# Peeling the tail of the steady loop and splitting the last batch into two halves across engines

A Trainium2 kernel in raw Bass, reviewed for correctness before it was run.

## The reference

~~~python
import numpy as np
import jax
import jax.numpy as jnp
def _softmax(x, axis=-1):
    return jax.nn.softmax(x, axis=axis)
def _gelu(x):
    return jax.nn.gelu(x, approximate=True)
def _silu(x):
    return jax.nn.silu(x)
def _sigmoid(x):
    return jax.nn.sigmoid(x)
def _layernorm(x, axis=-1, eps=1e-05):
    m = jnp.mean(x, axis=axis, keepdims=True)
    v = jnp.var(x, axis=axis, keepdims=True)
    return (x - m) / jnp.sqrt(v + eps)
def _scatter_add(tgt, idx, src, axis=0):
    return tgt.at[idx].add(src)
def _segment_sum(src, seg, n):
    return jax.ops.segment_sum(src, seg, n)
kernel_name = 'mk_adaln_ffn_d1_seqx_r8_f84b39'
def setup_inputs(seed: int=0):
    np.random.seed(seed)
    _w = jnp.asarray
    def _rec_inputs():
        import jax
        import jax.numpy as jnp
        _rk = jax.random.key(seed)
        x = -8.015e-05 + 0.9999 * jax.random.normal(jax.random.fold_in(_rk, 1), (16, 128, 256), jnp.float32)
        _lenS = 128 - jax.random.randint(jax.random.fold_in(_rk, 7), (16,), 0, max(1, 128 // 4) + 1, jnp.int32)
        _lenS2 = 128 - jax.random.randint(jax.random.fold_in(_rk, 8), (16,), 0, max(1, 128 // 4) + 1, jnp.int32)
        cond_1024 = 0.00191187 + 0.999416 * jax.random.normal(jax.random.fold_in(_rk, 11), (16, 128), jnp.float32)
        return (x, cond_1024)
    x, cond_1024 = _rec_inputs()
    def _L0_cond_setup():
        import jax, jax.numpy as jnp
        import numpy as np
        B, N, V_DIM, Q_DIM = (32, 100, 256, 128)
        key = jax.random.key(seed)
        k1, k2, k3, k4 = jax.random.split(key, 4)
        v = jax.random.normal(k1, (B, N, V_DIM), dtype=jnp.float32)
        q = jax.random.normal(k2, (B, Q_DIM), dtype=jnp.float32)
        W3 = jax.random.normal(k3, (Q_DIM, V_DIM), dtype=jnp.float32) * (1.0 / np.sqrt(Q_DIM))
        b3 = jnp.zeros((V_DIM,), dtype=jnp.float32)
        W2 = jax.random.normal(k4, (V_DIM, V_DIM), dtype=jnp.float32) * (1.0 / np.sqrt(V_DIM))
        b2 = jnp.zeros((V_DIM,), dtype=jnp.float32)
        return {'v': v, 'q': q, 'W3': W3, 'b3': b3, 'W2': W2, 'b2': b2}
    _L0_cond_all = _L0_cond_setup()
    _L0_cond_in = {k: v for k, v in _L0_cond_all.items() if k in ('W3', 'b3', 'W2', 'b2')}
    del _L0_cond_all
    def _L0_ffn_setup():
        import jax, jax.numpy as jnp
        import numpy as np
        EPS = 1e-05
        def _act_quant(x):
            scale = 127.0 / jnp.clip(jnp.max(jnp.abs(x), axis=-1, keepdims=True), EPS)
            return jnp.clip(jnp.round(x * scale), -128.0, 127.0) / scale
        def _weight_quant(w):
            scale = 1.0 / jnp.clip(jnp.mean(jnp.abs(w)), EPS)
            return jnp.clip(jnp.round(w * scale), -1.0, 1.0) / scale
        def _bitlinear(x, w):
            xq = x + jax.lax.stop_gradient(_act_quant(x) - x)
            wq = w + jax.lax.stop_gradient(_weight_quant(w) - w)
            return jnp.einsum('bsd,hd->bsh', xq, wq)
        key = jax.random.key(seed)
        k1, k2, k3 = jax.random.split(key, 3)
        B, S, D, H = (4, 512, 256, 1024)
        x = jax.random.normal(k1, (B, S, D), dtype=jnp.float32)
        w1 = jax.random.normal(k2, (H, D), dtype=jnp.float32) * (1.0 / np.sqrt(D))
        w2 = jax.random.normal(k3, (D, H), dtype=jnp.float32) * (1.0 / np.sqrt(H))
        return {'x': x, 'w1': w1, 'w2': w2}
    _L0_ffn_all = _L0_ffn_setup()
    _L0_ffn_in = {k: v for k, v in _L0_ffn_all.items() if k in ('w1', 'w2')}
    del _L0_ffn_all
    return {'x': x, 'cond_1024': cond_1024, 'L0_cond_W3': _L0_cond_in['W3'], 'L0_cond_b3': _L0_cond_in['b3'], 'L0_cond_W2': _L0_cond_in['W2'], 'L0_cond_b2': _L0_cond_in['b2'], 'L0_ffn_w1': _L0_ffn_in['w1'], 'L0_ffn_w2': _L0_ffn_in['w2']}
def reference(x, cond_1024, L0_cond_W3, L0_cond_b3, L0_cond_W2, L0_cond_b2, L0_ffn_w1, L0_ffn_w2):
    import jax
    import jax.numpy as jnp
    def _L0_cond_ref(v, q, W3, b3, W2, b2):
        import jax, jax.numpy as jnp
        import numpy as np
        B, N, V_DIM, Q_DIM = (32, 100, 256, 128)
        q_emb = jax.nn.relu(q @ W3 + b3)
        n = v.shape[1]
        v_sum = jnp.sum(v, axis=1, keepdims=True)
        x = (n * v + v_sum) * q_emb[:, None, :]
        return jax.nn.relu(x @ W2 + b2)
    def _L0_ffn_ref(x, w1, w2):
        import jax, jax.numpy as jnp
        import numpy as np
        EPS = 1e-05
        def _act_quant(x):
            scale = 127.0 / jnp.clip(jnp.max(jnp.abs(x), axis=-1, keepdims=True), EPS)
            return jnp.clip(jnp.round(x * scale), -128.0, 127.0) / scale
        def _weight_quant(w):
            scale = 1.0 / jnp.clip(jnp.mean(jnp.abs(w)), EPS)
            return jnp.clip(jnp.round(w * scale), -1.0, 1.0) / scale
        def _bitlinear(x, w):
            xq = x + jax.lax.stop_gradient(_act_quant(x) - x)
            wq = w + jax.lax.stop_gradient(_weight_quant(w) - w)
            return jnp.einsum('bsd,hd->bsh', xq, wq)
        h = _bitlinear(x, w1)
        h = jax.nn.gelu(h)
        return _bitlinear(h, w2)
    x = x + _L0_ffn_ref(_L0_cond_ref(x, cond_1024, L0_cond_W3, L0_cond_b3, L0_cond_W2, L0_cond_b2), L0_ffn_w1, L0_ffn_w2)
    return x
_drawn_inputs = setup_inputs
def setup_inputs(seed=0):
    import zlib
    import numpy as np
    out = dict(_drawn_inputs(seed))
    spreads = {'L0_cond_b3': (0.0, 0.1), 'L0_cond_b2': (0.0, 0.1)}
    factors = {}
    for name, (base, spread) in spreads.items():
        noise = np.random.default_rng([zlib.crc32(name.encode()), seed]).standard_normal(out[name].shape)
        drawn = base * np.exp(spread * noise) if base else spread * noise
        out[name] = jnp.asarray(drawn.astype(out[name].dtype))
    for name, factor in factors.items():
        out[name] = (out[name] * factor).astype(out[name].dtype)
    return out
~~~

## The kernel before

This version passed the check below.

~~~python
import concourse.bass as bass
from concourse import mybir
from contextlib import ExitStack
def adaln_bit_ffn_kernel(
    nc: bass.Bass,
    x: bass.AP,
    cond: bass.AP,
    cond_w3: bass.AP,
    cond_b3: bass.AP,
    cond_w2: bass.AP,
    cond_b2: bass.AP,
    ffn_w1: bass.AP,
    ffn_w2: bass.AP,
    out: bass.AP,
):
    fp32 = mybir.dt.float32
    bf16 = mybir.dt.bfloat16
    fp16 = mybir.dt.float16
    ALU = mybir.AluOpType
    ACT = mybir.ActivationFunctionType
    AX = mybir.AxisListType
    B, N, D = x.shape
    Q = cond.shape[1]
    H = ffn_w1.shape[0]
    P = 128
    C = D // P
    K = H // P
    KH = K // 2
    W = H * D
    EPS = 1e-5
    QMAX = 127.0
    Y_BASE = 128.0
    G_BASE = 1536.0
    W_BASE = 1.5 * 2.0 ** 23
    H_BANK = 512
    U = 2
    PAIRS = B // U
    Y_LAG, YT_LAG = 2, 4
    XT_SLOTS = 3
    G_LAG, O_LAG = 3, 4
    G_SLOTS, O_SLOTS = 4, 2
    B_PEEL = 4
    WARM_UP = 8
    X_LOADS = [(0, 2), (2, 4), (4, 6), (6, 8), (8, 12), (12, B)]
    ctx = ExitStack()
    with ctx:
        def sb(name, shape, dt):
            return ctx.enter_context(nc.sbuf_tensor(name, shape, dt))
        def sem(name):
            return ctx.enter_context(nc.semaphore(name))
        x_sb = sb("x_sb", [P, B, D], fp32)
        cond_sb = sb("cond_sb", [B + C, Q], fp32)
        condT = sb("condT", [Q, B + C], fp32)
        cw3 = sb("cw3", [Q, D], fp32)
        cw2 = sb("cw2", [P, C, D], fp32)
        cb2 = sb("cb2", [P, D], fp32)
        w1_f = sb("w1_f", [P, K * D], fp32)
        w2_f = sb("w2_f", [P, C * H], fp32)
        w1_q = sb("w1_q", [P, K, D], bf16)
        w2_q = sb("w2_q", [P, C, H], bf16)
        w1T = sb("w1T", [P, C, H], bf16)
        w2T = sb("w2T", [P, K, D], bf16)
        abs_scratch = sb("abs_scratch", [P, 2, K * D], fp32)
        ident = sb("ident", [P, P], fp32)
        ident_bf = sb("ident_bf", [P, P], bf16)
        ident_h = sb("ident_h", [P, P], fp16)
        ones = sb("ones", [P, P], fp32)
        minus_base = sb("minus_base", [P, 1], fp32)
        q = sb("q", [P, B, C], fp32)
        n_q = sb("n_q", [P, B, C], fp32)
        x_sum = sb("x_sum", [P, 2, U, C], fp32)
        x_sum_q = sb("x_sum_q", [P, 2, U, C], fp32)
        w_rows = sb("w_rows", [P, 2], fp32)
        w_mean = sb("w_mean", [P, 2], fp32)
        w_neg = sb("w_neg", [P, 2], fp32)
        w_inv = sb("w_inv", [P, 2], fp32)
        xxT = sb("xxT", [P, XT_SLOTS, U, C, N], fp32)
        y = sb("y", [P, 2, U, D], fp32)
        y_max = sb("y_max", [P, 2, U], fp32)
        y_step = sb("y_step", [P, B], fp32)
        y_inv = sb("y_inv", [P, 2, U], fp32)
        yq = sb("yq", [P, 2, U, D], bf16)
        yqT = sb("yqT", [P, C, B * N], bf16)
        h_scale = sb("h_scale", [P, B], fp32)
        g = sb("g", [P, G_SLOTS, H], fp32)
        g_max = sb("g_max", [P, G_SLOTS], fp32)
        g_step = sb("g_step", [P, G_SLOTS], fp32)
        g_inv = sb("g_inv", [P, G_SLOTS], fp32)
        o_scale = sb("o_scale", [P, B], fp32)
        gq = sb("gq", [P, G_SLOTS, H], fp16)
        gqT = sb("gqT", [P, G_SLOTS, K, N], bf16)
        banks = ctx.enter_context(nc.psum_tensor("banks", [P, 8, H_BANK], fp32))
        xT_ps = [banks[:, s, :].rearrange("p (u c n) -> p u c n", u=U, c=C) for s in (0, 1)]
        y_ps = [banks[:, s, :].rearrange("p (u d) -> p u d", u=U) for s in (2, 3)]
        yqT_ps = [banks[:, s, 0:U * D // 2].bitcast(bf16) for s in (4, 5)]
        w1T_ps = [banks[:, s, :].bitcast(bf16) for s in (6, 7)]
        w2T_ps = [banks[:, s, :].bitcast(bf16) for s in (2, 3)]
        small_ps = banks[:, 7, :]
        h_ps = [banks[:, 6:8, :], banks[:, 0:2, :]]
        gT_ps = [banks[:, s, :].bitcast(fp16) for s in (4, 5)]
        o_ps = [banks[:, s, 0:D] for s in (2, 3)]
        x_in = [sem(f"x_in{n}") for n in range(len(X_LOADS))]
        cond_in, cw3_in, cw2_in, cb2_in = (sem(n) for n in ("cond_in", "cw3_in", "cw2_in", "cb2_in"))
        w1_in, w2_in, stored = sem("w1_in"), sem("w2_in"), sem("stored")
        zeroed, ident_ok, ident16_ok, ones_ok = (sem(n) for n in ("zeroed", "ident_ok", "ident16_ok", "ones_ok"))
        condT_ps_ok, condT_ok, q_ps_ok, q_ok, n_q_ok = (
            sem(n) for n in ("condT_ps_ok", "condT_ok", "q_ps_ok", "q_ok", "n_q_ok"))
        w_rows_ok = [sem("w1_rows_ok"), sem("w2_rows_ok")]
        w_total_ok, w_mean_ok, w_inv_ok, w_clip_ok, w_based_ok = (
            sem(n) for n in ("w_total_ok", "w_mean_ok", "w_inv_ok", "w_clip_ok", "w_based_ok"))
        w_q_ok, wT_ps_ok, wT_act, wT_dve = (sem(n) for n in ("w_q_ok", "wT_ps_ok", "wT_act", "wT_dve"))
        xT_ps_ok, x_sum_ok, x_sum_q_ok, xxT_ok = (sem(n) for n in ("xT_ps_ok", "x_sum_ok", "x_sum_q_ok", "xxT_ok"))
        y_ps_ok, y_ok = sem("y_ps_ok"), sem("y_ok")
        y_step_ok, y_inv_ok, yq_ok, yqT_ps_ok, yqT_ok, h_scale_ok = (
            sem(n) for n in ("y_step_ok", "y_inv_ok", "yq_ok", "yqT_ps_ok", "yqT_ok", "h_scale_ok"))
        h_ok, g_ok, g_max_ok, g_step_ok, g_inv_ok, gq_ok = (
            sem(n) for n in ("h_ok", "g_ok", "g_max_ok", "g_step_ok", "g_inv_ok", "gq_ok"))
        gT_ps_ok, gqT_ok = sem("gT_ps_ok"), sem("gqT_ok")
        o_scale_ok, o_ps_ok, o_ok = sem("o_scale_ok"), sem("o_ps_ok"), sem("o_ok")
        waited = sem("waited")
        block = ctx.enter_context(nc.Block())
        def wait_apart(eng, s, value):
            eng.wait_ge(s, value)
            eng.sem_inc(waited, 1)
        def early(t, n):
            return isinstance(t, int) and t < n
        @block.sync
        def _(sp):
            def load_x(n):
                a, b = X_LOADS[n]
                sp.dma_start(x_sb[:, a:b, :], x[a:b].rearrange("b n d -> n b d")).then_inc(x_in[n], 16)
            load_x(0)
            sp.dma_start(cw3[:, :], cond_w3).then_inc(cw3_in, 16)
            load_x(1)
            load_x(2)
            load_x(3)
            sp.dma_start(w1_f[:, :].rearrange("p (k d) -> p k d", k=K),
                         ffn_w1.rearrange("(k p) d -> p k d", p=P)).then_inc(w1_in, 16)
            load_x(4)
            sp.dma_start(w2_f[:, :].rearrange("p (c h) -> p c h", c=C),
                         ffn_w2.rearrange("(c p) h -> p c h", p=P)).then_inc(w2_in, 16)
            load_x(5)
            with sp.Fori(0, B) as t:
                sp.wait_ge(o_ok, O_SLOTS + t + 1)
                sp.dma_start(out[bass.ds(t, 1)].rearrange("b n d -> n b d"),
                             x_sb[:, bass.ds(t, 1), :]).then_inc(stored, 16)
            sp.wait_ge(stored, 16 * B)
        @block.gpsimd
        def _(pool):
            nc.gpsimd.memset(ident[:, :], 0.0).then_inc(zeroed, 1)
            pool.wait_ge(zeroed, 1)
            nc.gpsimd.affine_select(out=ident[:, :], in_=ident[:, :], compare_op=ALU.not_equal, fill=1.0,
                                    base=0, pattern=[[-1, P]], channel_multiplier=1).then_inc(ident_ok, 1)
            def y_integers(p):
                pool.wait_ge(y_inv_ok, p + 1)
                if p >= 2:
                    pool.wait_ge(yqT_ps_ok, p - 1)
                for u in range(U):
                    last = nc.gpsimd.tensor_scalar(yq[:, p % 2, u, :], y[:, p % 2, u, :], y_inv[:, p % 2, u:u + 1],
                                                   Y_BASE, ALU.mult, ALU.add)
                last.then_inc(yq_ok, 1)
            def w_based(n, w_f):
                pool.wait_ge(w_clip_ok, n + 1)
                nc.gpsimd.tensor_scalar(w_f[:, :], w_f[:, :], w_inv[:, n:n + 1], W_BASE,
                                        ALU.mult, ALU.add).then_inc(w_based_ok, 1)
            def w_integers(n, w_f, w_q):
                pool.wait_ge(w_based_ok, n + 1)
                nc.gpsimd.tensor_scalar(w_q, w_f[:, :], -W_BASE, 1.0, ALU.add, ALU.mult).then_inc(w_q_ok, 1)
            def g_integers(t, s):
                pool.wait_ge(g_inv_ok, t + 1)
                if not early(t, G_SLOTS):
                    wait_apart(pool, gT_ps_ok, t + 1 - G_SLOTS)
                nc.gpsimd.tensor_scalar(gq[:, s, :], g[:, s, :], g_inv[:, s:s + 1], G_BASE,
                                        ALU.mult, ALU.add).then_inc(gq_ok, 1)
            y_integers(0)
            y_integers(1)
            w_based(0, w1_f)
            y_integers(2)
            w_integers(0, w1_f, w1_q[:, :, :].rearrange("p k d -> p (k d)"))
            y_integers(3)
            w_based(1, w2_f)
            y_integers(4)
            w_integers(1, w2_f, w2_q[:, :, :].rearrange("p c h -> p (c h)"))
            y_integers(5)
            y_integers(6)
            g_integers(0, 0)
            y_integers(7)
            for t in range(1, B_PEEL):
                g_integers(t, t)
            with pool.Fori(B_PEEL, B - 3, G_SLOTS) as i:
                for u in range(G_SLOTS):
                    g_integers(i + u, u)
        @block.scalar
        def _(act):
            act.dma_start(cond_sb[0:B, :], cond).then_inc(cond_in, 16)
            act.dma_start(cond_sb[B:B + C, :], cond_b3.rearrange("(c d) -> c d", c=C)).then_inc(cond_in, 16)
            act.dma_start(cw2[:, :, :], cond_w2.rearrange("(c p) e -> p c e", p=P)).then_inc(cw2_in, 16)
            act.dma_start(cb2[:, :], cond_b2.rearrange("(o e) -> o e", o=1).broadcast_to([P, D])).then_inc(cb2_in, 16)
            nc.scalar.preload_act_table(ACT.Gelu_apprx_tanh)
            def scaled_x(p):
                act.wait_ge(x_sum_q_ok, p + 1)
                if p == 0:
                    act.wait_ge(n_q_ok, 1)
                if p >= XT_SLOTS:
                    act.wait_ge(y_ps_ok, p + 1 - XT_SLOTS)
                for u in range(U):
                    for c in range(C):
                        last = nc.scalar.activation(xxT[:, p % XT_SLOTS, u, c, :], xT_ps[p % 2][:, u, c, :], ACT.Identity,
                                                    scale=n_q[:, U * p + u, c:c + 1], bias=x_sum_q[:, p % 2, u, c:c + 1])
                    last.then_inc(xxT_ok, 1)
            def turned_y(p):
                act.wait_ge(yqT_ps_ok, p + 1)
                nc.scalar.activation(
                    yqT[:, :, U * p * N:U * (p + 1) * N].rearrange("p c (u n) -> p u c n", u=U),
                    yqT_ps[p % 2].rearrange("p (u c n) -> p u c n", u=U, c=C),
                    ACT.Relu, bias=minus_base[:, :]).then_inc(yqT_ok, 1)
            def w_abs(n, w_f, w_in):
                act.wait_ge(w_in, 16)
                nc.scalar.activation(abs_scratch[:, n, :], w_f[:, :], ACT.Abs,
                                     accum_out=w_rows[:, n:n + 1]).then_inc(w_rows_ok[n], 1)
            def w_turned(n, wT_part, wT_ps):
                act.wait_ge(wT_ps_ok, n + 1)
                nc.scalar.copy(wT_part, wT_ps[0]).then_inc(wT_act, 1)
            for j in range(PAIRS):
                if j == 3:
                    w_abs(0, w1_f, w1_in)
                if j == PAIRS - 1:
                    w_turned(0, w1T[:, 0, :], w1T_ps)
                scaled_x(j)
                if j == 4:
                    w_abs(1, w2_f, w2_in)
                if j >= YT_LAG:
                    turned_y(j - YT_LAG)
            def gelu(t, s):
                act.wait_ge(h_ok, t + 1)
                if not early(t, G_SLOTS):
                    act.wait_ge(gq_ok, t + 1 - G_SLOTS)
                nc.scalar.activation(g[:, s, :], h_ps[s % 2].rearrange("p b n -> p (b n)"), ACT.Gelu_apprx_tanh,
                                     scale=h_scale[:, bass.ds(t, 1)]).then_inc(g_ok, 1)
            def turned_g(t, s):
                act.wait_ge(gT_ps_ok, t + 1)
                nc.scalar.activation(gqT[:, s, :, :].rearrange("p k n -> p (k n)"), gT_ps[s % 2], ACT.Copy,
                                     bias=-G_BASE).then_inc(gqT_ok, 1)
            act.wait_ge(h_scale_ok, 1)
            gelu(0, 0)
            turned_y(PAIRS - 4)
            gelu(1, 1)
            turned_y(PAIRS - 3)
            turned_y(PAIRS - 2)
            gelu(2, 2)
            w_turned(1, w2T[:, 0:KH, :].rearrange("p k d -> p (k d)"), w2T_ps)
            turned_y(PAIRS - 1)
            turned_g(0, 0)
            gelu(3, 3)
            act.wait_ge(h_scale_ok, 2)
            with act.Fori(B_PEEL, B - 3, G_SLOTS) as i:
                for u in range(G_SLOTS):
                    turned_g(i + u - G_LAG, (u - G_LAG) % G_SLOTS)
                    gelu(i + u, u)
            for i in range(B, B + G_LAG):
                turned_g(i - G_LAG, (i - G_LAG) % G_SLOTS)
        @block.vector
        def _(dve):
            nc.vector.memset(ones[:, :], 1.0).then_inc(ones_ok, 1)
            nc.vector.memset(minus_base[:, :], -Y_BASE)
            dve.wait_ge(ident_ok, 1)
            nc.vector.tensor_copy(ident_bf[:, :], ident[:, :]).then_inc(ident16_ok, 1)
            nc.vector.tensor_copy(ident_h[:, :], ident[:, :]).then_inc(ident16_ok, 1)
            def sums_of_x(p):
                dve.wait_ge(xT_ps_ok, p + 1)
                if p >= 2:
                    dve.wait_ge(x_sum_q_ok, p - 1)
                nc.vector.tensor_reduce(x_sum[:, p % 2], xT_ps[p % 2], AX.X, ALU.add).then_inc(x_sum_ok, 1)
            def sums_times_q(p):
                dve.wait_ge(x_sum_ok, p + 1)
                if p >= 2:
                    dve.wait_ge(xxT_ok, U * (p - 1))
                nc.vector.tensor_tensor(out=x_sum_q[:, p % 2], in0=x_sum[:, p % 2], in1=q[:, U * p:U * (p + 1), :],
                                        op=ALU.mult).then_inc(x_sum_q_ok, 1)
            dve.wait_ge(condT_ps_ok, 1)
            nc.vector.tensor_copy(condT[:, :], small_ps[:, 0:B + C]).then_inc(condT_ok, 1)
            sums_of_x(0)
            dve.wait_ge(condT_ok, 1)
            dve.wait_ge(q_ps_ok, 1)
            for c in range(C):
                nc.vector.tensor_scalar(q[:, :, c], small_ps[:, (c + 2) * B:(c + 3) * B], condT[:, B + c:B + c + 1], 0.0,
                                        ALU.add, ALU.max).then_inc(q_ok, 1)
            dve.wait_ge(q_ok, C)
            nc.vector.tensor_scalar(n_q[:, :, :], q[:, :, :], float(N), None, ALU.mult).then_inc(n_q_ok, 1)
            sums_times_q(0)
            def y_and_scale(p):
                s = p % 2
                dve.wait_ge(y_ps_ok, p + 1)
                if p >= 2:
                    dve.wait_ge(yq_ok, p - 1)
                for u in range(U):
                    nc.vector.tensor_tensor_reduce(out=y[:, s, u, :], in0=y_ps[s][:, u, :], in1=cb2[:, :], scale=1.0,
                                                   scalar=EPS, op0=ALU.add, op1=ALU.max,
                                                   accum_out=y_max[:, s, u:u + 1]).then_inc(y_ok, 1)
                dve.wait_ge(y_ok, U * (p + 1))
                nc.vector.tensor_scalar(y_step[:, U * p:U * (p + 1)], y_max[:, s, :], 1.0 / QMAX, None,
                                        ALU.mult).then_inc(y_step_ok, 1)
                dve.wait_ge(y_step_ok, p + 1)
                nc.vector.reciprocal(y_inv[:, s, :], y_step[:, U * p:U * (p + 1)]).then_inc(y_inv_ok, 1)
            def w_scale_and_clip(n, w_f):
                dve.wait_ge(w_total_ok, n + 1)
                nc.vector.tensor_scalar(w_mean[:, n:n + 1], small_ps[:, 4 * B + n:4 * B + n + 1], 1.0 / W, EPS,
                                        ALU.mult, ALU.max).then_inc(w_mean_ok, 1)
                dve.wait_ge(w_mean_ok, n + 1)
                nc.vector.tensor_scalar(w_neg[:, n:n + 1], w_mean[:, n:n + 1], -1.0, None, ALU.mult)
                nc.vector.reciprocal(w_inv[:, n:n + 1], w_mean[:, n:n + 1]).then_inc(w_inv_ok, 1)
                dve.wait_ge(w_inv_ok, n + 1)
                nc.vector.tensor_scalar(w_f[:, :], w_f[:, :], w_mean[:, n:n + 1], w_neg[:, n:n + 1],
                                        ALU.min, ALU.max).then_inc(w_clip_ok, 1)
            def w_turned(n, wT_part, wT_ps):
                dve.wait_ge(wT_ps_ok, n + 1)
                nc.vector.tensor_copy(wT_part, wT_ps[1]).then_inc(wT_dve, 1)
            def scale_of_h(a, b):
                dve.wait_ge(y_step_ok, b)
                nc.vector.tensor_scalar(h_scale[:, U * a:U * b], y_step[:, U * a:U * b], w_mean[:, 0:1], None,
                                        ALU.mult).then_inc(h_scale_ok, 1)
            dve.sem_inc(o_ok, O_SLOTS)
            for j in range(1, PAIRS):
                if j == PAIRS - 1:
                    w_turned(0, w1T[:, 1, :], w1T_ps)
                sums_of_x(j)
                sums_times_q(j)
                if j == 4:
                    w_scale_and_clip(0, w1_f)
                if j == 6:
                    w_scale_and_clip(1, w2_f)
                if j == PAIRS - 1:
                    scale_of_h(0, PAIRS - 3)
                if j == Y_LAG:
                    dve.wait_ge(cb2_in, 16)
                if j >= Y_LAG:
                    y_and_scale(j - Y_LAG)
            def g_largest(t, s):
                dve.wait_ge(g_ok, t + 1)
                nc.vector.tensor_reduce(g_max[:, s:s + 1], g[:, s, :], AX.X, ALU.max,
                                        apply_absolute_value=True).then_inc(g_max_ok, 1)
            def g_scale(t, s):
                dve.wait_ge(g_max_ok, t + 1)
                nc.vector.tensor_scalar(g_step[:, s:s + 1], g_max[:, s:s + 1], EPS, 1.0 / QMAX,
                                        ALU.max, ALU.mult).then_inc(g_step_ok, 1)
                dve.wait_ge(g_step_ok, t + 1)
                nc.vector.reciprocal(g_inv[:, s:s + 1], g_step[:, s:s + 1]).then_inc(g_inv_ok, 1)
                nc.vector.tensor_scalar(o_scale[:, bass.ds(t, 1)], g_step[:, s:s + 1], w_mean[:, 1:2], None,
                                        ALU.mult).then_inc(o_scale_ok, 1)
            def output(t, s):
                dve.wait_ge(o_ps_ok, t + 1)
                dve.wait_ge(o_scale_ok, t + 1)
                x_t = x_sb[:, bass.ds(t, 1), :].rearrange("p b d -> p (b d)")
                nc.vector.scalar_tensor_tensor(out=x_t, in0=o_ps[s % O_SLOTS], scalar=o_scale[:, bass.ds(t, 1)],
                                               in1=x_t, op0=ALU.mult, op1=ALU.add).then_inc(o_ok, 1)
            y_and_scale(PAIRS - 2)
            for i in range(B_PEEL):
                g_largest(i, i)
                g_scale(i, i)
                if i == 0:
                    y_and_scale(PAIRS - 1)
                    scale_of_h(PAIRS - 3, PAIRS)
                if i == 1:
                    w_turned(1, w2T[:, KH:K, :].rearrange("p k d -> p (k d)"), w2T_ps)
            with dve.Fori(B_PEEL, B - 3, G_SLOTS) as i:
                for u in range(G_SLOTS):
                    g_largest(i + u, u)
                    output(i + u - O_LAG, u)
                    g_scale(i + u, u)
            for i in range(B, B + O_LAG):
                output(i - O_LAG, i % G_SLOTS)
        @block.tensor
        def _(pe):
            def turn_x(p):
                for n, (a, b) in enumerate(X_LOADS):
                    if a == U * p:
                        pe.wait_ge(x_in[n], 16)
                if p >= 2:
                    pe.wait_ge(xxT_ok, U * (p - 1))
                for u in range(U):
                    for c in range(C):
                        last = nc.tensor.transpose(xT_ps[p % 2][:, u, c, :], x_sb[:, U * p + u, c * P:(c + 1) * P],
                                                   ident[:, :])
                last.then_inc(xT_ps_ok, 1)
            def y_product(p):
                if p >= 2:
                    pe.wait_ge(y_ok, U * (p - 1))
                for u in range(U):
                    pe.wait_ge(xxT_ok, U * p + u + 1)
                    for c in range(C):
                        last = nc.tensor.matmul(y_ps[p % 2][:, u, :], xxT[:, p % XT_SLOTS, u, c, :], cw2[:, c, :],
                                                start=c == 0, stop=c == C - 1)
                last.then_inc(y_ps_ok, 1)
            def turn_y(p):
                pe.wait_ge(yq_ok, p + 1)
                if p >= 2:
                    pe.wait_ge(yqT_ok, p - 1)
                for u in range(U):
                    for c in range(C):
                        at = (u * C + c) * N
                        last = nc.tensor.transpose(yqT_ps[p % 2][:, at:at + N], yq[:, p % 2, u, c * P:(c + 1) * P],
                                                   ident_bf[:, :])
                last.then_inc(yqT_ps_ok, 1)
            def w_total(n):
                pe.wait_ge(w_rows_ok[n], 1)
                if n == 0:
                    pe.wait_ge(q_ok, C)
                if n == 1:
                    pe.wait_ge(w_mean_ok, 1)
                nc.tensor.matmul(small_ps[:, 4 * B + n:4 * B + n + 1], ones[:, :], w_rows[:, n:n + 1],
                                 start=True, stop=True).then_inc(w_total_ok, 1)
            def turn_w1():
                pe.wait_ge(w_q_ok, 1)
                pe.wait_ge(w_mean_ok, 2)
                for c in range(C):
                    for k in range(K):
                        last = nc.tensor.transpose(w1T_ps[c][:, k * P:(k + 1) * P], w1_q[:, k, c * P:(c + 1) * P],
                                                   ident_bf[:, :])
                last.then_inc(wT_ps_ok, 1)
            def turn_w2():
                pe.wait_ge(w_q_ok, 2)
                pe.wait_ge(y_ok, B)
                for k in range(K):
                    for c in range(C):
                        at = (k % KH) * D + c * P
                        last = nc.tensor.transpose(w2T_ps[k // KH][:, at:at + P], w2_q[:, c, k * P:(k + 1) * P],
                                                   ident_bf[:, :])
                last.then_inc(wT_ps_ok, 1)
            def turn_cond():
                pe.wait_ge(cond_in, 32)
                nc.tensor.transpose(small_ps[:, 0:B + C], cond_sb[:, :], ident[0:B + C, 0:B + C]).then_inc(condT_ps_ok, 1)
            def q_product():
                pe.wait_ge(condT_ok, 1)
                pe.wait_ge(cw3_in, 16)
                for c in range(C):
                    at = (c + 2) * B
                    last = nc.tensor.matmul(small_ps[:, at:at + B], cw3[:, c * P:(c + 1) * P], condT[:, 0:B],
                                            start=True, stop=True)
                last.then_inc(q_ps_ok, 1)
            pe.wait_ge(ones_ok, 1)
            for _ in range(WARM_UP):
                nc.tensor.matmul(banks[:, 6, 0:P], ones[:, :], ones[:, :], start=True, stop=True)
            pe.wait_ge(ident_ok, 1)
            turn_cond()
            turn_x(0)
            q_product()
            turn_x(1)
            pe.wait_ge(ident16_ok, 2)
            pe.wait_ge(cw2_in, 16)
            for j in range(2, PAIRS):
                turn_x(j)
                if j == 4:
                    w_total(0)
                if j == 6:
                    w_total(1)
                if j == PAIRS - 1:
                    turn_w1()
                y_product(j - Y_LAG)
                if j >= YT_LAG:
                    turn_y(j - YT_LAG)
            def h_product(t, s):
                if not early(t, 2):
                    pe.wait_ge(g_ok, t - 1)
                for c in range(C):
                    for n in range(H // H_BANK):
                        last = nc.tensor.matmul(h_ps[s % 2][:, n, :], yqT[:, c, bass.ds(t * N, N)],
                                                w1T[:, c, n * H_BANK:(n + 1) * H_BANK], start=c == 0, stop=c == C - 1)
                last.then_inc(h_ok, 1)
            def turn_g(t, s):
                pe.wait_ge(gq_ok, t + 1)
                for k in range(K):
                    last = nc.tensor.transpose(gT_ps[s % 2][:, k * N:(k + 1) * N], gq[:, s, k * P:(k + 1) * P],
                                               ident_h[:, :])
                last.then_inc(gT_ps_ok, 1)
            def o_product(t, s):
                pe.wait_ge(gqT_ok, t + 1)
                pe.wait_ge(o_ok, t + 1)
                for k in range(K):
                    last = nc.tensor.matmul(o_ps[s % O_SLOTS], gqT[:, s, k, :], w2T[:, k, :],
                                            start=k == 0, stop=k == K - 1)
                last.then_inc(o_ps_ok, 1)
            pe.wait_ge(wT_act, 1)
            pe.wait_ge(wT_dve, 1)
            h_product(0, 0)
            y_product(PAIRS - 2)
            turn_y(PAIRS - 4)
            pe.wait_ge(xxT_ok, B)
            h_product(1, 1)
            y_product(PAIRS - 1)
            turn_y(PAIRS - 3)
            turn_y(PAIRS - 2)
            h_product(2, 2)
            turn_w2()
            turn_y(PAIRS - 1)
            pe.wait_ge(yqT_ok, PAIRS - 1)
            turn_g(0, 0)
            h_product(3, 3)
            pe.wait_ge(yqT_ok, PAIRS)
            pe.wait_ge(wT_act, 2)
            pe.wait_ge(wT_dve, 2)
            with pe.Fori(B_PEEL, B - 3, G_SLOTS) as i:
                for u in range(G_SLOTS):
                    turn_g(i + u - G_LAG, (u - G_LAG) % G_SLOTS)
                    h_product(i + u, u)
                    o_product(i + u - O_LAG, (u - O_LAG) % G_SLOTS)
            for i in range(B, B + O_LAG):
                if i - G_LAG < B:
                    turn_g(i - G_LAG, (i - G_LAG) % G_SLOTS)
                o_product(i - O_LAG, (i - O_LAG) % G_SLOTS)
_INS = ['x', 'cond_1024', 'L0_cond_W3', 'L0_cond_b3', 'L0_cond_W2', 'L0_cond_b2', 'L0_ffn_w1', 'L0_ffn_w2']
_OUT = ((16, 128, 256), 'float32')
def kernel(**inputs):
    import numpy as _np
    import concourse.bacc as _bacc
    from concourse import mybir as _mybir
    from concourse.bass_utils import run_bass_kernel_spmd as _run
    nc = _bacc.Bacc("TRN2", target_bir_lowering=False, num_devices=1)
    arrays, args = {}, []
    for name in _INS:
        a = _np.ascontiguousarray(inputs[name])
        arrays[f"in_{name}_dram"] = a
        args.append(nc.dram_tensor(f"in_{name}_dram", a.shape, _mybir.dt.from_np(a.dtype), kind="ExternalInput").ap())
    shape, dtype = _OUT
    args.append(nc.dram_tensor("out_dram", shape, _mybir.dt.from_np(_np.dtype(dtype)), kind="ExternalOutput").ap())
    adaln_bit_ffn_kernel(nc, *args)
    r = _run(nc, [arrays], core_ids=[0])
    return r.results[0]["out_dram"]
~~~

## The change

The steady loops of all four compute engines now stop one trip earlier. Batches 12 to 14 are unrolled, and batch 15 is handled in two halves of 512 hidden columns to shorten the dependency chain at the end. The first half of the last h product is released to the activation before the second half is finished. Quantisation of the last batch is shared by VectorE and GpSimd, and evacuation of its transposes by ScalarE and VectorE, so the final output product can start on the first four K tiles early.

~~~diff
--- before.py
+++ after.py
@@ -25,8 +25,9 @@
     P = 128
     C = D // P
     K = H // P
     KH = K // 2
+    HH = H // 2
     W = H * D
     EPS = 1e-5
     QMAX = 127.0
     Y_BASE = 128.0
@@ -39,8 +40,9 @@
     XT_SLOTS = 3
     G_LAG, O_LAG = 3, 4
     G_SLOTS, O_SLOTS = 4, 2
     B_PEEL = 4
+    LAST = (B - 1) % G_SLOTS
     WARM_UP = 8
     X_LOADS = [(0, 2), (2, 4), (4, 6), (6, 8), (8, 12), (12, B)]
     ctx = ExitStack()
     with ctx:
@@ -87,8 +89,9 @@
         g_step = sb("g_step", [P, G_SLOTS], fp32)
         g_inv = sb("g_inv", [P, G_SLOTS], fp32)
         o_scale = sb("o_scale", [P, B], fp32)
         gq = sb("gq", [P, G_SLOTS, H], fp16)
+        half_max = sb("half_max", [P, 2], fp32)
         gqT = sb("gqT", [P, G_SLOTS, K, N], bf16)
         banks = ctx.enter_context(nc.psum_tensor("banks", [P, 8, H_BANK], fp32))
         xT_ps = [banks[:, s, :].rearrange("p (u c n) -> p u c n", u=U, c=C) for s in (0, 1)]
         y_ps = [banks[:, s, :].rearrange("p (u d) -> p u d", u=U) for s in (2, 3)]
@@ -115,8 +118,10 @@
             sem(n) for n in ("y_step_ok", "y_inv_ok", "yq_ok", "yqT_ps_ok", "yqT_ok", "h_scale_ok"))
         h_ok, g_ok, g_max_ok, g_step_ok, g_inv_ok, gq_ok = (
             sem(n) for n in ("h_ok", "g_ok", "g_max_ok", "g_step_ok", "g_inv_ok", "gq_ok"))
         gT_ps_ok, gqT_ok = sem("gT_ps_ok"), sem("gqT_ok")
+        h_half_ok, g_half_ok, half_max_ok, gq_half_ok, gT_half_ok, gqT_half_ok = (
+            sem(n) for n in ("h_half_ok", "g_half_ok", "half_max_ok", "gq_half_ok", "gT_half_ok", "gqT_half_ok"))
         o_scale_ok, o_ps_ok, o_ok = sem("o_scale_ok"), sem("o_ps_ok"), sem("o_ok")
         waited = sem("waited")
         block = ctx.enter_context(nc.Block())
         def wait_apart(eng, s, value):
@@ -186,11 +191,17 @@
             g_integers(0, 0)
             y_integers(7)
             for t in range(1, B_PEEL):
                 g_integers(t, t)
-            with pool.Fori(B_PEEL, B - 3, G_SLOTS) as i:
+            with pool.Fori(B_PEEL, B - B_PEEL - 3, G_SLOTS) as i:
                 for u in range(G_SLOTS):
                     g_integers(i + u, u)
+            for t in range(B - B_PEEL, B - 1):
+                g_integers(t, t % G_SLOTS)
+            pool.wait_ge(g_inv_ok, B)
+            pool.wait_ge(gT_ps_ok, B - G_SLOTS)
+            nc.gpsimd.tensor_scalar(gq[:, LAST, HH:H], g[:, LAST, HH:H], g_inv[:, LAST:LAST + 1], G_BASE,
+                                    ALU.mult, ALU.add).then_inc(gq_ok, 1)
         @block.scalar
         def _(act):
             act.dma_start(cond_sb[0:B, :], cond).then_inc(cond_in, 16)
             act.dma_start(cond_sb[B:B + C, :], cond_b3.rearrange("(c d) -> c d", c=C)).then_inc(cond_in, 16)
@@ -252,14 +263,28 @@
             turned_y(PAIRS - 1)
             turned_g(0, 0)
             gelu(3, 3)
             act.wait_ge(h_scale_ok, 2)
-            with act.Fori(B_PEEL, B - 3, G_SLOTS) as i:
+            with act.Fori(B_PEEL, B - B_PEEL - 3, G_SLOTS) as i:
                 for u in range(G_SLOTS):
                     turned_g(i + u - G_LAG, (u - G_LAG) % G_SLOTS)
                     gelu(i + u, u)
-            for i in range(B, B + G_LAG):
+            for i in range(B - B_PEEL, B - 1):
                 turned_g(i - G_LAG, (i - G_LAG) % G_SLOTS)
+                gelu(i, i % G_SLOTS)
+            turned_g(B - 1 - G_LAG, (B - 1 - G_LAG) % G_SLOTS)
+            act.wait_ge(h_half_ok, 1)
+            act.wait_ge(gq_ok, B - G_SLOTS)
+            nc.scalar.activation(g[:, LAST, 0:HH], h_ps[LAST % 2][:, 0, :], ACT.Gelu_apprx_tanh,
+                                 scale=h_scale[:, B - 1:B]).then_inc(g_half_ok, 1)
+            act.wait_ge(h_ok, B)
+            nc.scalar.activation(g[:, LAST, HH:H], h_ps[LAST % 2][:, 1, :], ACT.Gelu_apprx_tanh,
+                                 scale=h_scale[:, B - 1:B]).then_inc(g_ok, 1)
+            for t in range(B - G_LAG, B - 1):
+                turned_g(t, t % G_SLOTS)
+            act.wait_ge(gT_half_ok, 1)
+            nc.scalar.activation(gqT[:, LAST, 0:KH, :].rearrange("p k n -> p (k n)"), gT_ps[1][:, 0:HH], ACT.Copy,
+                                 bias=-G_BASE).then_inc(gqT_half_ok, 1)
         @block.vector
         def _(dve):
             nc.vector.memset(ones[:, :], 1.0).then_inc(ones_ok, 1)
             nc.vector.memset(minus_base[:, :], -Y_BASE)
@@ -361,15 +386,38 @@
                     y_and_scale(PAIRS - 1)
                     scale_of_h(PAIRS - 3, PAIRS)
                 if i == 1:
                     w_turned(1, w2T[:, KH:K, :].rearrange("p k d -> p (k d)"), w2T_ps)
-            with dve.Fori(B_PEEL, B - 3, G_SLOTS) as i:
+            with dve.Fori(B_PEEL, B - B_PEEL - 3, G_SLOTS) as i:
                 for u in range(G_SLOTS):
                     g_largest(i + u, u)
                     output(i + u - O_LAG, u)
                     g_scale(i + u, u)
-            for i in range(B, B + O_LAG):
+            for i in range(B - B_PEEL, B - 1):
+                g_largest(i, i % G_SLOTS)
                 output(i - O_LAG, i % G_SLOTS)
+                g_scale(i, i % G_SLOTS)
+            dve.wait_ge(g_half_ok, 1)
+            nc.vector.tensor_reduce(half_max[:, 0:1], g[:, LAST, 0:HH], AX.X, ALU.max,
+                                    apply_absolute_value=True).then_inc(half_max_ok, 1)
+            dve.wait_ge(g_ok, B)
+            nc.vector.tensor_reduce(half_max[:, 1:2], g[:, LAST, HH:H], AX.X, ALU.max,
+                                    apply_absolute_value=True).then_inc(half_max_ok, 1)
+            dve.wait_ge(half_max_ok, 2)
+            nc.vector.tensor_tensor(out=g_max[:, LAST:LAST + 1], in0=half_max[:, 0:1], in1=half_max[:, 1:2],
+                                    op=ALU.max).then_inc(g_max_ok, 1)
+            g_scale(B - 1, LAST)
+            dve.wait_ge(g_inv_ok, B)
+            dve.wait_ge(gT_ps_ok, B - G_SLOTS)
+            nc.vector.tensor_scalar(gq[:, LAST, 0:HH], g[:, LAST, 0:HH], g_inv[:, LAST:LAST + 1], G_BASE,
+                                    ALU.mult, ALU.add).then_inc(gq_half_ok, 1)
+            for t in range(B - O_LAG - 1, B - 2):
+                output(t, t % G_SLOTS)
+            dve.wait_ge(gT_ps_ok, B)
+            nc.vector.tensor_scalar(gqT[:, LAST, KH:K, :].rearrange("p k n -> p (k n)"), gT_ps[0][:, 0:HH], -G_BASE,
+                                    None, ALU.add).then_inc(gqT_ok, 1)
+            for t in range(B - 2, B):
+                output(t, t % G_SLOTS)
         @block.tensor
         def _(pe):
             def turn_x(p):
                 for n, (a, b) in enumerate(X_LOADS):
@@ -497,17 +545,46 @@
             h_product(3, 3)
             pe.wait_ge(yqT_ok, PAIRS)
             pe.wait_ge(wT_act, 2)
             pe.wait_ge(wT_dve, 2)
-            with pe.Fori(B_PEEL, B - 3, G_SLOTS) as i:
+            with pe.Fori(B_PEEL, B - B_PEEL - 3, G_SLOTS) as i:
                 for u in range(G_SLOTS):
                     turn_g(i + u - G_LAG, (u - G_LAG) % G_SLOTS)
                     h_product(i + u, u)
                     o_product(i + u - O_LAG, (u - O_LAG) % G_SLOTS)
-            for i in range(B, B + O_LAG):
-                if i - G_LAG < B:
-                    turn_g(i - G_LAG, (i - G_LAG) % G_SLOTS)
+            for i in range(B - B_PEEL, B - 1):
+                turn_g(i - G_LAG, (i - G_LAG) % G_SLOTS)
+                h_product(i, i % G_SLOTS)
                 o_product(i - O_LAG, (i - O_LAG) % G_SLOTS)
+            turn_g(B - 1 - G_LAG, (B - 1 - G_LAG) % G_SLOTS)
+            pe.wait_ge(g_ok, B - 2)
+            for n, done in enumerate([h_half_ok, h_ok]):
+                for c in range(C):
+                    last = nc.tensor.matmul(h_ps[LAST % 2][:, n, :], yqT[:, c, (B - 1) * N:B * N],
+                                            w1T[:, c, n * H_BANK:(n + 1) * H_BANK], start=c == 0, stop=c == C - 1)
+                last.then_inc(done, 1)
+            for t in range(B - 1 - O_LAG, B - 2):
+                o_product(t, t % G_SLOTS)
+                if t + 2 <= B - 2:
+                    turn_g(t + 2, (t + 2) % G_SLOTS)
+            pe.wait_ge(gq_half_ok, 1)
+            for k in range(KH):
+                last = nc.tensor.transpose(gT_ps[1][:, k * N:(k + 1) * N], gq[:, LAST, k * P:(k + 1) * P], ident_h[:, :])
+            last.then_inc(gT_half_ok, 1)
+            pe.wait_ge(gq_ok, B)
+            pe.wait_ge(gqT_ok, B - 1)
+            for k in range(KH):
+                last = nc.tensor.transpose(gT_ps[0][:, k * N:(k + 1) * N], gq[:, LAST, (KH + k) * P:(KH + k + 1) * P],
+                                           ident_h[:, :])
+            last.then_inc(gT_ps_ok, 1)
+            o_product(B - 2, (B - 2) % G_SLOTS)
+            pe.wait_ge(o_ok, B)
+            for half, done in enumerate([gqT_half_ok, gqT_ok]):
+                pe.wait_ge(done, B if half else 1)
+                for k in range(half * KH, (half + 1) * KH):
+                    last = nc.tensor.matmul(o_ps[LAST % O_SLOTS], gqT[:, LAST, k, :], w2T[:, k, :],
+                                            start=k == 0, stop=k == K - 1)
+            last.then_inc(o_ps_ok, 1)
 _INS = ['x', 'cond_1024', 'L0_cond_W3', 'L0_cond_b3', 'L0_cond_W2', 'L0_cond_b2', 'L0_ffn_w1', 'L0_ffn_w2']
 _OUT = ((16, 128, 256), 'float32')
 def kernel(**inputs):
     import numpy as _np
~~~

## The check

The check is the build for the chip, then a run in the instruction-level simulator with its race detector on. The run must end, and the outputs must be finite and agree with the reference within bounds. The ways it can end:

A. it passes
B. a data race: two accesses to the same memory (SBUF, PSUM or DRAM) that nothing orders, a PSUM bank conflict among them
C. a semaphore race: a wait that different increments can meet, or an increment or clear that is not ordered with a wait and can change what the wait sees
D. deadlock or hang: instructions wait on each other for ever, whether the build finds the cycle, the simulator stops, or the run times out
E. NaN or inf turns up in an output or on the way
F. wrong values: finite, but they differ from the reference by more than the check allows
G. a read of memory that was never written or still holds another tile's data, or an access out of bounds
H. the build refuses the kernel: no space, an operand or instruction that the hardware rules do not allow, or a check of the builder such as low-precision accumulation
I. the chip stops the program with an error

## The review, before the run

**Trip counts.** `Fori(B_PEEL, B - B_PEEL - 3, G_SLOTS)` is (4, 9, 4), so i is 4 and 8 and t covers 4..11.
- Pool runs `g_integers` 12, 13, 14 and then its half of 15.
- ACT runs `turned_g` 9, 10, 11 beside `gelu` 12, 13, 14. It then runs `turned_g` 12, the two gelu halves, `turned_g` 13 and 14, and its half of 15.
- PE runs `turn_g` 9..11, 12, 13, 14 and `o_product` 8..10, 11, 12, 13, 14. It also runs the split last batch.
- DVE runs `output` 8..10, then 11..13, then 14 and 15.

Every index occurs exactly once.

**Counts.** `g_ok`, `h_ok`, `gq_ok`, `g_max_ok`, `g_inv_ok`, `gT_ps_ok` and `gqT_ok` each end at 16. `o_ok` ends at 2 + 16 = 18, which the last store needs.

**h banks.** `h_ps[LAST % 2]` is banks 0 and 1, last used by t=13. `pe.wait_ge(g_ok, B - 2)` is 14, which is gelu(13). ACT reads bank 0 after `h_half_ok` while PE writes bank 1, so no bank is shared.

**g slot 3.** ACT waits for `gq_ok` 12 before writing. That covers Pool's read at t=11 and, through `g_inv_ok`, the DVE reduction. The same chain protects `g_inv[:, 3]` when DVE rewrites it.

**gq slot 3.** DVE and Pool write disjoint column ranges. Both wait for `gT_ps_ok` 12, which is turn_g(11), the previous reader. PE reads the first half after `gq_half_ok` and the second after `gq_ok` 16.

**gT banks 4 and 5.** `turn_g(t)` has no wait of its own for evacuation and relies on `o_product(t-2)` preceding it.
- turn_g(12) follows o_product(10), turn_g(13) follows 11, and turn_g(14) follows 12.
- The first half of 15 goes to bank 5 after o_product(13), which waited for `gqT_ok` 14, so turned_g(13) is finished.
- The second half goes to bank 4 after `pe.wait_ge(gqT_ok, B - 1)`, so turned_g(14) is finished.

**gqT slot 3.** Its last reader is o_product(11). Both halves are written after later PE transposes signal.

**o banks.** o_product(14) waits for `o_ok` 15, which is output(12). The last product writes bank 3 after `pe.wait_ge(o_ok, B)`, which is 2 + 14 and therefore output(13). The accumulation over k=0..7 has one start and one stop, with only a wait inside.

**Least trusted place: `gqT_ok` has two incrementing engines.** ACT makes increments 1..15 and DVE makes the 16th. DVE first waits for `gT_ps_ok` 16, and PE signals that only after seeing `gqT_ok` 15. The 16th increment therefore cannot stand in for an ACT one. The repeated wait for 15 in o_product(14) is already satisfied by then.

**Deadlock.** DVE blocks on `gT_ps_ok` 16 only after output(13).
- That output needs o_product(13), which needs output(11) and turned_g(13).
- turned_g(13) follows the gelu halves, and PE issued their h products before o_product(11).
- The second transposes need Pool's half, which needs `g_inv_ok` 16 from DVE before output(11).

No cycle appears.

**Same-engine reads.** `half_max_ok` 2, `g_max_ok` 16 and `g_inv_ok` 16 are all waited for on DVE before the dependent reads.

**Shapes and numerics.**
- Each half is 512 columns: `gT_ps[1][:, 0:HH]` matches four K tiles of 128.
- The second transposes read `(KH + k) * P`, and DVE writes `KH:K`.
- The maximum of the two absolute maxima equals the old row maximum.
- Adding 1536 and storing as fp16 rounds to integers as on Pool, and subtracting 1536 leaves integers exact in bf16.
- All new SBUF and PSUM ranges are written before they are read. Six new semaphores and an 8-byte tile per partition fit easily.

**Operands.** VectorE reads only one PSUM tensor in the new `tensor_scalar`, and GpSimd touches only SBUF. The Trainium skill's PSUM page ("PSUM — Partial Sum Buffer") requires both.

Chances: A 86%, B 4%, C 4%, D 2%, E 0.5%, F 1.5%, G 0.5%, H 1%, I 0.5%.

Forecast: A

## The result

The version passed the check.

## Which parts matter

Each of these was run through the same check:

- the change without its part at lines 256 to 262 (from `with act.Fori(B_PEEL, B - 3, G_SLOTS) as i:`) of the kernel before: deadlocked ("DeadlockException: Deadlock detected! / simulate(): machine quiescent with 36 timeline(s) still parked — deadlock: /   core 0 I-1222: parked on DeviceAcquire { device: Engine { engine: PE, component: WAIT_STAGE }, role: OTHER, parts: DeviceParts { mask: 65535, mode: 0 } }")
- the change without its part at lines 365 to 372 (from `with dve.Fori(B_PEEL, B - 3, G_SLOTS) as i:`) of the kernel before: deadlocked ("DeadlockException: Deadlock detected! / simulate(): machine quiescent with 14 timeline(s) still parked — deadlock: /   core 0 I-1204: parked on DeviceAcquire { device: Engine { engine: PE, component: WAIT_STAGE }, role: OTHER, parts: DeviceParts { mask: 65535, mode: 0 } }")
- the change without its part at lines 501 to 510 (from `with pe.Fori(B_PEEL, B - 3, G_SLOTS) as i:`) of the kernel before: deadlocked ("DeadlockException: Deadlock detected! / simulate(): machine quiescent with 11 timeline(s) still parked — deadlock: /   core 0 I-1147: parked on SemWait { wait: SyncWait { sync_type: semaphore, id: 152, ant_name: Some("gqT_ok"), wait_mode: sem_ge_imm, wait_value: Some(14), wait_reg: None }, receive_overhead_ns: 12 }")

## Why

The run settles the result: the check passed, so it ended without deadlock, race report or wrong value. What follows is why, read from the code.

**Semaphore `gqT_ok`, incremented by two engines.** ScalarE supplies increments 1 to 15 and VectorE the 16th. VectorE evacuates only after `dve.wait_ge(gT_ps_ok, B)`. PE reaches 16 on that semaphore only after `pe.wait_ge(gqT_ok, B - 1)`. So the 16th increment cannot stand in for a ScalarE one. The same wait keeps the second-half transposes out of bank 4 until `turned_g(14)` has read it. Dropping that line would lose both guarantees (not run).

**h banks 0 and 1.** `pe.wait_ge(g_ok, B - 2)` waits for 14, which is gelu(13), the last reader. ScalarE then reads bank 0 while PE writes bank 1.

**gq slot 3.** VectorE writes columns `0:HH` and GpSimd `HH:H`, both after `gT_ps_ok` reaches 12. Had GpSimd kept a full `g_integers(15)`, both engines would write the first half with nothing ordering them (not run).

**Output banks.** The last product writes bank 3 after `pe.wait_ge(o_ok, B)`. That is 2 plus 14 outputs, so output(13) has read the bank.

**Order on VectorE.** Outputs 11 to 13 stand before `dve.wait_ge(gT_ps_ok, B)`. If they stood after it, PE's o_product(13) would wait for `o_ok` 14, which is output(11). VectorE, stopped before output(11), would wait for transposes that PE issues after o_product(13). That is a cycle (not run).

**The runs with a part left out.** All three deadlock, since the tails exchange new semaphores.
- Without the PE part, `h_half_ok` never rises. ScalarE stops at `act.wait_ge(h_half_ok, 1)`, which precedes turned_g(13) in its order. Old PE code issues h_product(15), later turn_g(14), and then o_product(13), which needs `gqT_ok` 14. The message names exactly that semaphore with `wait_value: Some(14)`.
- Without the VectorE part, `gq_half_ok` never rises. By the code, PE finishes o_product(13) and stops at `pe.wait_ge(gq_half_ok, 1)`. VectorE's old tail later stops at output(14), which needs the o_product(14) that PE places after that wait.
- Without the ScalarE part, `g_half_ok` never rises. VectorE stops at `dve.wait_ge(g_half_ok, 1)`, ahead of output(11). PE gets through o_product(12) and stops in o_product(13) at `o_ok` 14.

The messages of the last two show only an instruction parked on PE's `WAIT_STAGE`, so those two chains come from the code.

**Not settled.** No run leaves out the GpSimd part or a single wait. No timing is shown, so nothing says the tail is faster. The error margin is not shown either.

## On a chip

The pass does not show that the chip rounds VectorE's fp16 write of `gq[:, LAST, 0:HH]` as it rounds GpSimd's write of the other half; nothing shown settles this. The PSUM argument rests on the code: in the tail PE, ScalarE and VectorE are kept on different banks or ordered by semaphore waits, not all of which are quoted above.

## The review in hindsight

The forecast was right. The deciding step was tracing `gqT_ok` across its two incrementing engines: "PE signals that only after seeing `gqT_ok` 15". That one observation closed both the semaphore question and the reuse of bank 4. The deadlock trace also named the right links, placing turned_g(13) behind the gelu halves. The run without the PE part stops on that link.

One ordering went unchecked. In the old loop, `output(i + u - O_LAG, u)` waited on `o_scale_ok` before `g_scale` rewrote the same `g_step` slot. Now `g_scale(B - 1, LAST)` precedes output(11), so no wait on `o_scale_ok` 12 stands between the batch-11 read of `g_step[:, 3]` and its rewrite. Both accesses are on VectorE. Its `dve.wait_ge(g_step_ok, t + 1)` at t=12 waits on an instruction issued after that read, and the Trainium skill's page "PSUM — Partial Sum Buffer" calls VectorE's queue strict FIFO. The place is therefore safe, but the review's section on same-engine accesses listed only read-after-write pairs.

"Both halves are written after later PE transposes signal" for gqT slot 3 is correct but does not name the waits, `gT_half_ok` and `gT_ps_ok` 16.

## What to carry to other kernels

When a loop tail is peeled and split over engines, list the batch indices each engine runs and count every semaphore to its final value. The three left-out runs show that leaving ScalarE, VectorE or PE on its old tail deadlocks this kernel. Where two engines increment one semaphore, find the wait that forces the earlier increments before the last one. When the order of calls inside the tail changes, recheck which old waits used to protect slot reuse, same-engine write-after-read included.
